# Last half-pair's feed-forward in two feature chunks, pipelined across the tensor, scalar and vector engines

A Trainium2 kernel in raw Bass, reviewed for correctness before it was run.

## The reference

~~~python
import numpy as np
import jax
import jax.numpy as jnp
def _softmax(x, axis=-1):
    return jax.nn.softmax(x, axis=axis)
def _gelu(x):
    return jax.nn.gelu(x, approximate=True)
def _silu(x):
    return jax.nn.silu(x)
def _sigmoid(x):
    return jax.nn.sigmoid(x)
def _layernorm(x, axis=-1, eps=1e-05):
    m = jnp.mean(x, axis=axis, keepdims=True)
    v = jnp.var(x, axis=axis, keepdims=True)
    return (x - m) / jnp.sqrt(v + eps)
def _scatter_add(tgt, idx, src, axis=0):
    return tgt.at[idx].add(src)
def _segment_sum(src, seg, n):
    return jax.ops.segment_sum(src, seg, n)
kernel_name = 'mk_xattn_ffn_d1_seqx_r8_81d914'
def setup_inputs(seed: int=0):
    np.random.seed(seed)
    _w = jnp.asarray
    def _rec_inputs():
        import jax
        import jax.numpy as jnp
        _rk = jax.random.key(seed)
        x = -0.0002928 + 1 * jax.random.normal(jax.random.fold_in(_rk, 1), (8, 56, 128), jnp.float32)
        _lenS = 56 - jax.random.randint(jax.random.fold_in(_rk, 7), (8,), 0, max(1, 56 // 4) + 1, jnp.int32)
        _lenS2 = 1500 - jax.random.randint(jax.random.fold_in(_rk, 8), (8,), 0, max(1, 1500 // 4) + 1, jnp.int32)
        _ctx_1024P = jax.random.normal(jax.random.fold_in(_rk, 11), (8, 16, 128), jnp.float32)
        _ctx_1024c = jax.random.dirichlet(jax.random.fold_in(_rk, 511), 0.3 * jnp.ones((16,), jnp.float32), (8, 1500))
        _ctx_1024t = jnp.einsum('bsk,bkd->bsd', _ctx_1024c, _ctx_1024P)
        _ctx_1024t = _ctx_1024t * jax.lax.rsqrt(jnp.mean(jnp.square(_ctx_1024t)) + 1e-12) * 0.953939
        ctx_1024 = -1.39393e-06 + 0.999914 * (_ctx_1024t + 0.3 * jax.random.normal(jax.random.fold_in(_rk, 611), (8, 1500, 128), jnp.float32))
        _validS = jnp.arange(56)[None, :] < _lenS[:, None]
        _validS2 = jnp.arange(1500)[None, :] < _lenS2[:, None]
        _causal = jnp.tril(jnp.ones((56, 56), dtype=bool))
        mask_BxS_ik0 = jnp.where(jnp.broadcast_to(_validS[:, :], (8, 56)), 0, 1).astype(jnp.int32)
        return (x, ctx_1024, mask_BxS_ik0)
    x, ctx_1024, mask_BxS_ik0 = _rec_inputs()
    def _L0_xattn_setup():
        import jax, jax.numpy as jnp
        import numpy as np
        HEADS = 16
        DIM_HEAD = 64
        SCALE = DIM_HEAD ** (-0.5)
        MASK_NEG = 1000000.0
        def _split_heads(t):
            b, n, _ = t.shape
            return t.reshape(b, n, HEADS, DIM_HEAD).transpose(0, 2, 1, 3)
        key = jax.random.key(seed)
        ks = jax.random.split(key, 6)
        B, N, M, D = (2, 256, 256, 128)
        inner = HEADS * DIM_HEAD
        x = jax.random.normal(ks[0], (B, N, D), dtype=jnp.float32)
        context = jax.random.normal(ks[1], (B, M, D), dtype=jnp.float32)
        mask = jax.random.randint(ks[2], (B, N), 0, 2, dtype=jnp.int32)
        Wq = jax.random.normal(ks[3], (D, inner), dtype=jnp.float32) * D ** (-0.5)
        Wkv = jax.random.normal(ks[4], (D, 2 * inner), dtype=jnp.float32) * D ** (-0.5)
        Wout = jax.random.normal(ks[5], (inner, D), dtype=jnp.float32) * inner ** (-0.5)
        bout = jnp.zeros((D,), dtype=jnp.float32)
        return {'x': x, 'context': context, 'mask': mask, 'Wq': Wq, 'Wkv': Wkv, 'Wout': Wout, 'bout': bout}
    _L0_xattn_all = _L0_xattn_setup()
    _L0_xattn_in = {k: v for k, v in _L0_xattn_all.items() if k in ('Wq', 'Wkv', 'Wout', 'bout')}
    del _L0_xattn_all
    def _L0_ffn_setup():
        import jax, jax.numpy as jnp
        import numpy as np
        NUM_EXPERTS = 8
        D_MODEL = 128
        D_FF = 512
        BATCH, SEQ = (2, 512)
        key = jax.random.key(seed)
        k_x, k_w1, k_w2 = jax.random.split(key, 3)
        x = jax.random.normal(k_x, (BATCH, SEQ, D_MODEL), dtype=jnp.float32)
        w1 = jax.random.normal(k_w1, (NUM_EXPERTS, D_MODEL, D_FF), dtype=jnp.float32) * (1.0 / np.sqrt(D_MODEL))
        b1 = jnp.zeros((NUM_EXPERTS, D_FF), dtype=jnp.float32)
        w2 = jax.random.normal(k_w2, (NUM_EXPERTS, D_FF, D_MODEL), dtype=jnp.float32) * (1.0 / np.sqrt(D_FF))
        b2 = jnp.zeros((NUM_EXPERTS, D_MODEL), dtype=jnp.float32)
        return {'x': x, 'w1': w1, 'b1': b1, 'w2': w2, 'b2': b2}
    _L0_ffn_all = _L0_ffn_setup()
    _L0_ffn_in = {k: v for k, v in _L0_ffn_all.items() if k in ('w1', 'b1', 'w2', 'b2')}
    del _L0_ffn_all
    return {'x': x, 'ctx_1024': ctx_1024, 'mask_BxS_ik0': mask_BxS_ik0, 'L0_xattn_Wq': _L0_xattn_in['Wq'], 'L0_xattn_Wkv': _L0_xattn_in['Wkv'], 'L0_xattn_Wout': _L0_xattn_in['Wout'], 'L0_xattn_bout': _L0_xattn_in['bout'], 'L0_ffn_w1': _L0_ffn_in['w1'], 'L0_ffn_b1': _L0_ffn_in['b1'], 'L0_ffn_w2': _L0_ffn_in['w2'], 'L0_ffn_b2': _L0_ffn_in['b2']}
def reference(x, ctx_1024, mask_BxS_ik0, L0_xattn_Wq, L0_xattn_Wkv, L0_xattn_Wout, L0_xattn_bout, L0_ffn_w1, L0_ffn_b1, L0_ffn_w2, L0_ffn_b2):
    import jax
    import jax.numpy as jnp
    def _L0_xattn_ref(x, context, mask, Wq, Wkv, Wout, bout):
        import jax, jax.numpy as jnp
        import numpy as np
        HEADS = 16
        DIM_HEAD = 64
        SCALE = DIM_HEAD ** (-0.5)
        MASK_NEG = 1000000.0
        def _split_heads(t):
            b, n, _ = t.shape
            return t.reshape(b, n, HEADS, DIM_HEAD).transpose(0, 2, 1, 3)
        kv = context @ Wkv
        k, v = jnp.split(kv, 2, axis=-1)
        q = x @ Wq
        q, k, v = (_split_heads(q), _split_heads(k), _split_heads(v))
        dots = jnp.einsum('bhnd,bhmd->bhnm', q, k) * SCALE
        dots = dots - (1.0 - mask.astype(jnp.float32))[:, None, :, None] * MASK_NEG
        attn = jax.nn.softmax(dots, axis=-1)
        out = jnp.einsum('bhnm,bhmd->bhnd', attn, v)
        b, h, n, d = out.shape
        out = out.transpose(0, 2, 1, 3).reshape(b, n, h * d)
        return out @ Wout + bout
    def _L0_ffn_ref(x, w1, b1, w2, b2):
        import jax, jax.numpy as jnp
        import numpy as np
        NUM_EXPERTS = 8
        D_MODEL = 128
        D_FF = 512
        BATCH, SEQ = (2, 512)
        B, S, D = x.shape
        E = w1.shape[0]
        T = B * S // E
        tokens = x.reshape(E, T, D)
        h = jnp.einsum('etd,edf->etf', tokens, w1) + b1[:, None, :]
        h = jax.nn.gelu(h)
        y = jnp.einsum('etf,efd->etd', h, w2) + b2[:, None, :]
        return y.reshape(B, S, D)
    x = x + _L0_xattn_ref(_layernorm(x, axis=-1), ctx_1024, mask_BxS_ik0, L0_xattn_Wq, L0_xattn_Wkv, L0_xattn_Wout, L0_xattn_bout)
    x = x + _L0_ffn_ref(_layernorm(x, axis=-1), L0_ffn_w1, L0_ffn_b1, L0_ffn_w2, L0_ffn_b2)
    return x
_drawn_inputs = setup_inputs
def setup_inputs(seed=0):
    import zlib
    import numpy as np
    out = dict(_drawn_inputs(seed))
    spreads = {'L0_xattn_bout': (0.0, 0.1), 'L0_ffn_b1': (0.0, 0.1), 'L0_ffn_b2': (0.0, 0.1)}
    factors = {}
    for name, (base, spread) in spreads.items():
        noise = np.random.default_rng([zlib.crc32(name.encode()), seed]).standard_normal(out[name].shape)
        drawn = base * np.exp(spread * noise) if base else spread * noise
        out[name] = jnp.asarray(drawn.astype(out[name].dtype))
    for name, factor in factors.items():
        out[name] = (out[name] * factor).astype(out[name].dtype)
    return out
~~~

## The kernel before

This version passed the check below.

Parts that the change does not touch are left out, as marked.

~~~python
from contextlib import ExitStack
import concourse.bass as bass
from concourse import mybir
F32 = mybir.dt.float32
F32R = mybir.dt.float32r
I32 = mybir.dt.int32
ALU = mybir.AluOpType
ACT = mybir.ActivationFunctionType
AX = mybir.AxisListType
HEADS = 16
DIM_HEAD = 64
SCALE = DIM_HEAD ** -0.5
MASK_NEG = 1000000.0
LN_EPS = 1e-5
GELU_CUBIC = 0.044715
GELU_SLOPE = 2.0 * (2.0 / 3.141592653589793) ** 0.5
P = 128
class Batch:
    def __init__(self, i, off):
        self.i, self.off, self.parity = i, off, off % 2
    def at(self, c, k):
        if self.i is None:
# ... lines 23 to 49 left out
def xattn_ffn(nc, x_pairs, ctx, ctx_t, mask_q, wq_t, wk_t, wv_t, w_out, b_out, w1, b1_t, w2, b2, out):
    B, N, D = out.shape
    M = ctx.shape[1]
    E, _, FF = w1.shape
    TM = 12
    MT = M // TM
    Q = HEADS * N
    QT = Q // P
    CH = Q // 2
    KM = 3
    MC = M // KM
    PAIRS = B // 2
    ROUNDS = PAIRS - 1
    FT = FF // P
    HP = HEADS // 2
    TOK = 64
    CHAINS, RING, LAST_DMA = 3, 4, 8
    SUM_PARTS = [9, 1, 10, 2, 11]
    SUMS = len(SUM_PARTS)
    SPLIT = [2, 4, 6, 7, 8, 9]
    PV_ORDER = [0, 1, 2, 3, 5, 4, 6, 7, 8, 9, 10, 11]
    SPLITS, CTX_HI_AT = len(SPLIT), (5, 11)
    CTX_PARTS = [slice(0, 3), slice(3, 6)]
    assert D == P and MT * TM == M and QT * P == Q and MC * KM == M and E == B and LAST_DMA % CHAINS == CHAINS - 1
    REFINE_AT, ATT_N_AT, Z_AT = (3, 3), (4, 3), (6, 2)
    QK_HI_AT = (0, 0)
    MAX_AT = [
# ... lines 77 to 81 left out
    SUM_AT, Y_AT, ZT_AT, HID_AT, OUT_AT = (3, 0), (5, 2), (7, 2), (8, 1), (11, 2)
    SUM_DRAINED, SUM_LO_AT = (3, 2), (1, 3)
    FOLD_AT = [(3, 0), (3, 2)]
    FIRST_SHIFT_AT, SHIFT_AT = (0, 1), (TM - 2, 3)
    ADD_AT = {(10, 2): (0,), (11, 0): (1, 2)}
    ADD_LATE = (3, 4)
    LAST_ADD_AT = {(10, 0): (0, 1), (11, 0): (2, 3)}
    GELU_AT = (9, 1)
    BEHIND = 2
    assert all(len(m) == QT * KM and FIRST_SHIFT_AT < m[0] and m[-1] < (TM - 2, 0) for m in MAX_AT)
    FIRST_JOBS = 2 + 2 * QT * KM + 2 + 4 + 2
    ROUND_JOBS = 2 * (QT * KM + 2 + 2) + 4
    with ExitStack() as stack:
        def sb(name, shape, dt=F32):
            return stack.enter_context(nc.sbuf_tensor(name, shape, dt))
        def sem(name):
            return stack.enter_context(nc.semaphore(name))
# ... lines 99 to 155 left out
        ps_s = stack.enter_context(nc.psum_tensor("ps_s", [P, 2, 2, 512], F32))
        ps_a = stack.enter_context(nc.psum_tensor("ps_a", [P, 2, 512], F32))
        ps_x = stack.enter_context(nc.psum_tensor("ps_x", [P, 2, 512], F32))
# ... lines 159 to 188 left out
        def ex(t):
            return ex_all[:, t if t < CHAINS else CHAINS + (t - CHAINS) % RING, :]
        def ctx_split(b, part):
            if part == 1:
                return ctx_sb[0:MT, b.parity, 7:10, :]
# ... lines 194 to 197 left out
            return SPLIT[:-1] if b.off == B - 1 else SPLIT
        def buffer_free(n):
            return read_by(SPLIT[n - 2]) if n >= 2 else read_by(SPLIT[SPLITS - 2 + n]) - TM
        def summed(t):
            return 1 + (SUM_PARTS.index(t) if t else 0)
        def added_by_dma(eng, b, t):
            adds = LAST_DMA // CHAINS
            eng.wait_ge(ex_added[t % CHAINS], b.at(16 * adds, 16 * (t // CHAINS)))
        def half(t):
            return t.rearrange("p (c q) -> p c q", c=2)
        def folded_heads(w, n):
            return w[:, :, :].rearrange("p (j r) d -> p r j d", r=2)[:, n % 2, 4 * (n // 2):4 * (n // 2) + 4, :]
        def tokens_of(first, end):
            return xn_t[:, first:end, :].rearrange("p i (e n) -> p (i e) n", e=2)[:, :, 0:N]
        def later_bank(h):
            return ps_a[:, h % 2, 0:(B - 2) * N].rearrange("p (b n) -> p b n", n=N)
        def new_jobs():
            return Tally(ROUND_JOBS, ROUNDS)
        @block.sync
        def _(sp):
            sp.dma_start(x_tok[:, :, :], x_pairs).then_inc(x_in, 16)
            for half_in, j in zip(wqk_in, (0, HP // 2)):
                for w, w_t in enumerate((wq_t, wk_t)):
                    sp.dma_start(wqk_raw[:, w, j:j + HP // 2], w_t[:, j:j + HP // 2]).then_inc(half_in, 16)
            def load_ctxt(b):
                n = b.at(1, 0)
                wait(sp, ctxt_lo_ready, b.at(KM, 0))
                sp.dma_start(ctxt_raw[:, :], ctx_t[bass.ds(n, 1), :, :].rearrange("a d m -> d (a m)")).then_inc(ctxt_in, 16)
            def load_ctx(b):
                n = b.at(1, 0)
                wait(sp, pv_done, b.at(TM, -TM))
                sp.dma_start(ctx_sb[0:MT, b.parity, :, :], ctx[bass.ds(n, 1), :, :].rearrange("a (t p) d -> p (a t) d", t=TM)).then_inc(ctx_in[b.parity], 16)
            def load_batch(b):
                load_ctxt(b)
                load_ctx(b)
            def load_experts(i):
                sp.dma_start(w1_sb[:, :, :], w1[bass.ds(i * 2, 2), :, :].rearrange("e d f -> d e f")).then_inc(ffn_in, 16)
                for e in range(2):
                    sp.dma_start(w2_sb[:, e, :, :], w2[bass.ds(i * 2 + e, 1), :, :].rearrange("a (t p) d -> p (a t) d", p=P)).then_inc(ffn_in, 16)
            def store_batch(i, e):
                sp.dma_start(out[bass.ds(i * 2 + e, 1), :, :].rearrange("a n d -> (a n) d"),
                             out_sb[TOK * e:TOK * e + N, :]).then_inc(out_stored, 16)
            def store_pair(i, drained):
                sp.wait_ge(job_free, drained)
                for e in range(2):
                    store_batch(i, e)
                sp.wait_ge(out_stored, i * 32 + 32)
            load_ctxt(Batch(None, 0))
            sp.dma_start(mask_sb[:, :], mask_q).then_inc(small_in, 16)
            sp.dma_start(b1_sb[:, :], b1_t).then_inc(small_in, 16)
            sp.dma_start(b2_sb[:, :, :], b2).then_inc(small_in, 16)
            sp.dma_start(bout_sb[:, :], b_out).then_inc(small_in, 16)
# ... lines 250 to 253 left out
            sp.wait_ge(fold_drained, 4)
            sp.dma_start(ex_all[MT:P, :, :], ex_sum[0:P - MT, 1, :].unsqueeze(1).to_broadcast([P - MT, CHAINS + RING, Q])).then_inc(rows_cleared, 16)
            load_batch(Batch(None, 1))
            load_experts(0)
# ... lines 258 to 266 left out
            for e, drained in enumerate((2 + 3 + 2 + 2, 2 + 4 + 2 + 4)):
                sp.wait_ge(job_free, FIRST_JOBS + ROUNDS * ROUND_JOBS + drained)
                store_batch(ROUNDS, e)
            sp.wait_ge(out_stored, 32 * PAIRS)
        @block.tensor
        def _(pe):
            jobs = new_jobs()
            def job():
                wait(pe, job_free, jobs.value(jobs.n - 1))
                bank = jobs.n % 2
                jobs.add()
                return ps_x[:, bank, :]
            def fold_pair(banks, raw, m, filled):
                for j in range(4):
                    cols = slice(j * P, (j + 1) * P)
# ... lines 282 to 360 left out
            def last_probs_ctx(b, c):
                for t in (TM - 2, TM - 1):
                    pe.wait_ge(ex_ready, b.at(TM, TM + c))
                    mm = nc.tensor.matmul(ps_a[:, c, 0:CH], ctx_sb[0:MT, b.parity, t, :], ex(t)[0:MT, c * CH:(c + 1) * CH],
                                          start=False, stop=(t == TM - 1))
                mm.then_inc(last_half, 1)
            def max_job(b, k, t):
                bank = job()
                u = b.parity
                nc.tensor.matmul(bank[:, 0:MC], qk_hi[:, u, t * P:(t + 1) * P], ctxt_hi[:, u, k * MC:(k + 1) * MC],
                                 start=True, stop=True).then_inc(job_ready, 1)
            def sum_jobs(b):
                pe.wait_ge(sum_lo_ready, b.at(1, 1))
                for c in range(2):
                    bank = job()
                    cols = slice(c * CH, (c + 1) * CH)
                    nc.tensor.matmul(bank[:, 0:CH], ones_r[0:MT, :], sum_hi[0:MT, cols], start=True, stop=False)
                    nc.tensor.matmul(bank[:, 0:CH], ones_r[0:MT, :], sum_lo[0:MT, cols], start=False, stop=True).then_inc(job_ready, 1)
            def last_sum_job(b, c):
                bank = job()
                pe.wait_ge(ex_summed, b.at(SUMS, SUMS + c))
                nc.tensor.matmul(bank[:, 0:CH], ones[0:MT, :], ex_sum[0:MT, b.parity, c * CH:(c + 1) * CH],
                                 start=True, stop=True).then_inc(job_ready, 1)
            def y_job(pair):
                bank = job()
                for h in range(HEADS):
                    if h == 0:
                        pe.wait_ge(att_n_ready, 1 + (pair.at_pair(1, 2) if pair.half is None else B - 1 + pair.half))
                    if h == HP and pair.half == 1:
                        pe.wait_ge(att_n_ready, 1 + B + 1)
# ... lines 391 to 394 left out
                    else:
                        mm = nc.tensor.matmul(bank[pair.tokens(), 0:D], att_n[:, h, pair.tokens()], w_vo[:, h, :],
                                              start=(h == 0), stop=(h == HEADS - 1))
                mm.then_inc(job_ready, 1)
            zt_drained = [None]
            def zt_job(pair):
                bank = job()
                pe.wait_ge(z_ready, pair.at_pair(1))
                tokens = pair.tokens()
                nc.tensor.transpose(bank[:, tokens], z[tokens, :], ident[tokens, tokens]).then_inc(job_ready, 1)
                zt_drained[0] = jobs.value()
            def hidden_job(pair):
                bank = job()
                pe.wait_ge(job_free, zt_drained[0])
                pe.wait_ge(ffn_in, pair.at_pair(1, 48))
                for e in pair.experts():
                    for f in range(FT):
                        g = e * FT + f
                        mm = nc.tensor.matmul(bank[:, g * TOK:(g + 1) * TOK], w1_sb[:, e, f * P:(f + 1) * P],
                                              z_t[:, e * TOK:(e + 1) * TOK], start=True, stop=True)
                mm.then_inc(job_ready, 1)
            def out_job(pair):
                bank = job()
                pe.wait_ge(gelu_ready, pair.at_pair(1))
                for f in range(FT):
                    for e in pair.experts():
                        mm = nc.tensor.matmul(bank[e * TOK:(e + 1) * TOK, 0:D], hid[:, e * FT + f, :], w2_sb[:, e, f, :],
                                              start=(f == 0), stop=(f == FT - 1))
                mm.then_inc(job_ready, 1)
            def shift_jobs():
                for _ in range(2):
                    c = jobs.n % 2
                    shift_rows(job()[:, 0:CH], P, c, start=True).then_inc(job_ready, 1)
            def iteration(b, prepare=True, pair=None):
                def jobs_at(at):
                    if b.off == 0 and at == FIRST_SHIFT_AT:
                        shift_jobs()
                    if prepare and at == SHIFT_AT:
                        pe.wait_ge(shift_ready, b.later(1).at(1, 1))
                        shift_jobs()
                    if b.off == 0 and at in FOLD_AT:
                        fold_vo_jobs(FOLD_AT.index(at))
                    if b.off > 0 and at == SUM_AT:
                        sum_jobs(b.later(-1))
                    if prepare and at in MAX_AT[b.parity]:
                        k, t = divmod(MAX_AT[b.parity].index(at), QT)
                        if t == 0:
                            pe.wait_ge(ctxt_hi_in[k], b.at(16, 16))
# ... lines 443 to 451 left out
                for t in range(TM):
# ... lines 453 to 460 left out
                    jobs_at((t, 3))
            def xnt_job(first, end, step):
                bank = job()
                pe.wait_ge(xn_ready, step)
                for i in range(first, end):
                    mm = nc.tensor.transpose(bank[:, (i - first) * P:(i - first + 1) * P], xn_tok[:, i, :], ident[:, :])
                mm.then_inc(job_ready, 1)
            def keep_clock(n):
                for _ in range(n):
# ... lines 470 to 475 left out
            xnt_job(0, 1, 1)
            pe.wait_ge(job_free, jobs.value())
            maxima = 0
            def next_max():
# ... lines 480 to 496 left out
            for j in (2, 3):
                first_queries(j)
                next_max()
            pe.wait_ge(job_free, xnt_jobs)
            for h in range(HEADS):
                next_max()
                if h < HEADS - BEHIND:
                    later_queries(h)
            assert maxima == QT * KM
            iteration(Batch(None, 0))
            with pe.Fori(0, ROUNDS) as i:
                jobs.enter(i)
                iteration(Batch(i, 1))
                iteration(Batch(i, 2), pair=Pair(i))
            jobs.leave()
            last = Batch(None, B - 1)
            iteration(last, prepare=False, pair=Pair(None, ROUNDS, half=0))
            for c in range(2):
                last_sum_job(last, c)
            for c in range(2):
                last_probs_ctx(last, c)
            pair = Pair(None, ROUNDS, half=1)
            y_job(pair)
            out_job(Pair(None, ROUNDS, half=0))
            keep_clock(4)
            zt_job(pair)
            hidden_job(pair)
            keep_clock(8)
            out_job(pair)
        @block.scalar
        def _(act):
            jobs = new_jobs()
            steps = Tally(2 * 2 + 1 + 1, ROUNDS)
            def exponentials(b, t):
                src = ps_s[0:MT, t % 2, :, 0:CH]
                act.wait_ge(scores_ready, b.at(TM, t + 1))
                if b.i is None and b.off == 0 and t == 0:
                    act.wait_ge(rows_cleared, 16)
                if t < CHAINS:
                    wait(act, ex_summed, b.at(SUMS, summed(t) - SUMS))
                elif t < CHAINS + RING:
                    before = max(s for s in range(CHAINS, TM) if (s - t) % RING == 0)
                    wait(act, pv_done, b.at(TM, read_by(before) - TM))
                    if before > LAST_DMA:
                        wait(act, ex_summed, b.at(SUMS, summed(before) - SUMS))
                else:
                    act.wait_ge(pv_done, b.at(TM, read_by(t - RING)))
                    added_by_dma(act, b, t - RING)
                if b.off == B - 1 and t == TM - 1:
                    for c in range(2):
                        nc.scalar.activation(ex(t)[0:MT, c * CH:(c + 1) * CH], ps_s[0:MT, t % 2, c, 0:CH], ACT.Exp,
                                             scale=SCALE).then_inc(ex_ready, 1)
                    return
                nc.scalar.activation(half(ex(t)[0:MT, :]), src, ACT.Exp, scale=SCALE).then_inc(ex_ready, 1)
            def ex_high_part(b, n):
                t = SPLIT[n]
                act.wait_ge(ex_ready, b.at(TM, t + 1))
                wait(act, pv_done, b.at(TM, buffer_free(n)))
                nc.scalar.copy(ex_hi[0:MT, n % 2, :], ex(t)[0:MT, :]).then_inc(ex_hi_ready, 1)
            def ctx_high_part(b, part):
                act.wait_ge(ctx_in[b.parity], b.at_every_other(16, 16))
                nc.scalar.copy(ctx_hi[0:MT, b.parity, CTX_PARTS[part], :], ctx_split(b, part)).then_inc(ctx_hi_ready[part], 1)
            def seed(b, t):
                act.wait_ge(ex_ready, b.at(TM, t - 1))
                nc.scalar.copy(ps_s[0:MT, t % 2, :, 0:CH], half(shift_row[0:MT, b.parity, :])).then_inc(seeded, 1)
            def first_seed(b):
                act.wait_ge(job_ready, jobs.value())
                act.wait_ge(ex_ready, b.at(TM, -1))
                nc.scalar.copy(ps_s[0:MT, 0, :, 0:CH], ps_x[0:MT, :, 0:CH]).then_inc(seeded, 1)
                nc.scalar.copy(half(shift_row[:, b.parity, :]), ps_x[:, :, 0:CH]).then_inc(job_free, 2)
            def att_out(b):
                act.wait_ge(pv_done, b.at(TM, TM))
                act.wait_ge(att_n_ready, b.at(1, 1))
                nc.scalar.copy(half(att[:, :]), ps_a[:, :, 0:CH]).then_inc(att_ready, 1)
            def sum_high_part(b):
                act.wait_ge(ex_summed, b.at(SUMS, SUMS))
                nc.scalar.copy(sum_hi[0:MT, :], ex_sum[0:MT, b.parity, :]).then_inc(sum_hi_ready, 1)
            def inverse_sums(b):
                act.wait_ge(att_n_ready, b.at(1, 1))
                logs = []
                def logarithm(c):
                    n = jobs.n
                    jobs.add()
                    act.wait_ge(job_ready, jobs.value(n + 1))
                    nc.scalar.activation(log_sum[:, c * CH:(c + 1) * CH], ps_x[:, n % 2, 0:CH], ACT.Ln).then_inc(act_step, 1)
                    logs.append(steps.add())
                def inverse(c):
                    cols = slice(c * CH, (c + 1) * CH)
                    act.wait_ge(act_step, logs[c])
                    nc.scalar.activation(inv_sum[:, cols], log_sum[:, cols], ACT.Exp, scale=-1.0).then_inc(inv_ready, 1)
                logarithm(0)
                if b.off == B - 1:
                    inverse(0)
                    logarithm(1)
                else:
                    logarithm(1)
                    inverse(0)
                inverse(1)
            def inverse_std(rows, first, end, value):
                act.wait_ge(var_ready, value)
                nc.scalar.activation(logv[rows, first:end], veps[rows, first:end], ACT.Ln).then_inc(act_step, 1)
                act.wait_ge(act_step, steps.add())
                nc.scalar.activation(rstd0[rows, first:end], logv[rows, first:end], ACT.Exp, scale=-0.5).then_inc(rstd_ready, 1)
            def gelu_exp(pair):
                act.wait_ge(gelu_in_ready, pair.at_pair(1))
                g = pair.tokens(2 * FT)
                nc.scalar.activation(hid_e[:, g, :], hid_u[:, g, :], ACT.Exp, scale=-GELU_SLOPE).then_inc(gelu_exp_ready, 1)
            def gelu_sigmoid(pair):
                act.wait_ge(gelu_capped, pair.at_pair(1))
                g = pair.tokens(2 * FT)
                nc.scalar.activation(hid_e[:, g, :], hid_u[:, g, :], ACT.Ln, bias=1.0).then_inc(act_step, 1)
                act.wait_ge(act_step, steps.add())
                nc.scalar.activation(hid_u[:, g, :], hid_e[:, g, :], ACT.Exp, scale=-1.0).then_inc(sigmoid_ready, 1)
            def iteration(b, prepare=True, pair=None):
                first = b.i is None and b.off == 0
                for t in range(TM):
                    if t == SUM_AT[0] and b.off > 0:
                        jobs.n += sum(at < SUM_AT for at in MAX_AT[b.parity]) if prepare else 0
                        inverse_sums(b.later(-1))
                        jobs.n += sum(at > SUM_AT for at in MAX_AT[b.parity]) if prepare else 0
                        jobs.n += 3 if pair is not None else 0
                    if pair is not None:
                        if t == Y_AT[0] + 1:
                            inverse_std(pair.tokens(), 0, 1, pair.at_pair(3))
                        if t == GELU_AT[0]:
                            gelu_exp(pair)
# ... lines 623 to 625 left out
                    if t + 2 < TM:
                        if t == 0 and first:
                            jobs.n += 2
                            act.wait_ge(job_free, jobs.value())
                        seed(b, t + 2)
                    elif prepare:
# ... lines 632 to 634 left out
                        else:
                            act.wait_ge(job_free, jobs.value())
                            seed(b.later(1), 1)
                    if t == 0 and b.off > 0:
# ... lines 639 to 670 left out
            drain_queries(2)
            drain_queries(3)
            for h in range(HEADS):
                drain_later_queries(h)
            jobs.n = 2 + QT * KM
            iteration(Batch(None, 0))
            with act.Fori(0, ROUNDS) as i:
                jobs.enter(i)
                steps.enter(i)
                iteration(Batch(i, 1))
                iteration(Batch(i, 2), pair=Pair(i))
            jobs.leave()
            steps.leave()
            last = Batch(None, B - 1)
            iteration(last, prepare=False, pair=Pair(None, ROUNDS, half=0))
            inverse_sums(last)
            pair = Pair(None, ROUNDS, half=1)
            inverse_std(pair.tokens(), 0, 1, pair.at_pair(3))
            gelu_exp(pair)
            gelu_sigmoid(pair)
        @block.vector
        def _(dve):
            jobs = new_jobs()
            steps = Tally(2 * (3 + 1) + 3 + 2 + 1, ROUNDS)
            drained = [None]
            def step(ins):
                ins.then_inc(vec_step, 1)
                dve.wait_ge(vec_step, steps.add())
            def filled():
                n = jobs.n
                dve.wait_ge(job_ready, jobs.value(n + 1))
                jobs.add()
                return ps_x[:, n % 2, :]
            def add_to_sum(b, n):
                t = SUM_PARTS[n]
                dst = ex_sum[0:MT, b.parity, :]
                left = ex(0)[0:MT, :] if n == 0 else dst
                if n == 0:
# ... lines 709 to 727 left out
            def max_part(k, t):
                nc.vector.tensor_reduce(chunk_max[:, k, t:t + 1], filled()[:, 0:MC], AX.X, ALU.max).then_inc(job_free, 1)
            def shifts(b):
                dve.wait_ge(job_free, jobs.value())
                step(nc.vector.tensor_reduce(row_max[:, 0, :], chunk_max[:, :, :].rearrange("p k t -> p t k"), AX.X, ALU.max))
                pen = negpen[:, b.off * QT:(b.off + 1) * QT] if b.i is None else negpen[:, bass.ds(b.at(QT, 0), QT)]
# ... lines 734 to 737 left out
                nc.vector.tensor_tensor(shift_diag[:, :, :],
                                        ident8[:, :].unsqueeze(1).to_broadcast([P, QT, P]),
                                        row_max[:, 2, :].unsqueeze(2).to_broadcast([P, QT, P]), ALU.mult).then_inc(shift_ready, 1)
            def ctxt_hi_chunk(b, k):
                dve.wait_ge(ctxt_in, b.at(16, 16))
# ... lines 743 to 746 left out
            def drain_sum(b, c):
                bank = filled()
                cols = slice(c * CH, (c + 1) * CH)
                dve.wait_ge(inv_ready, b.at(2, c + 1))
                nc.vector.tensor_tensor(log_sum[:, cols], bank[:, 0:CH], inv_sum[:, cols], ALU.mult).then_inc(job_free, 1)
                drained[0] = jobs.value()
            def refine_inverse(first=0, end=HEADS):
# ... lines 754 to 757 left out
            def normalise_att(b, first=0, end=HEADS):
                cols = slice(first * N, end * N)
                dve.wait_ge(att_ready, b.at(1, 1))
                nc.vector.tensor_tensor(att_n[:, first:end, TOK * b.parity:TOK * b.parity + N],
                                        att[:, cols].rearrange("p (h n) -> p h n", n=N),
                                        inv_sum[:, cols].rearrange("p (h n) -> p h n", n=N), ALU.mult).then_inc(att_n_ready, 1)
            def normalise_last(b, c):
                dve.wait_ge(last_half, c + 1)
                nc.vector.tensor_tensor(att_n[:, c * HP:(c + 1) * HP, TOK * b.parity:TOK * b.parity + N],
                                        ps_a[:, c, 0:CH].rearrange("p (h n) -> p h n", n=N),
                                        inv_sum[:, c * CH:(c + 1) * CH].rearrange("p (h n) -> p h n", n=N),
                                        ALU.mult).then_inc(att_n_ready, 1)
            def refine_rstd(rows, first, end, value):
                c = slice(first, end)
                dve.wait_ge(rstd_ready, value)
                step(nc.vector.tensor_tensor(corr[rows, c], veps[rows, c], rstd0[rows, c], ALU.mult))
                step(nc.vector.tensor_tensor(rstd[rows, c], corr[rows, c], rstd0[rows, c], ALU.mult))
                step(nc.vector.tensor_scalar(corr[rows, c], rstd[rows, c], -0.5, 1.5, ALU.mult, ALU.add))
                step(nc.vector.tensor_tensor(rstd[rows, c], corr[rows, c], rstd0[rows, c], ALU.mult))
            def refine_rstd_of_pair(r, value):
                dve.wait_ge(rstd_ready, value)
                step(nc.vector.scalar_tensor_tensor(out=corr[r, 0:1], in0=half_veps[r, 0:1], scalar=rstd0[r, 0:1], in1=rstd0[r, 0:1],
                                                    op0=ALU.mult, op1=ALU.mult))
                step(nc.vector.scalar_tensor_tensor(out=rstd[r, 0:1], in0=corr[r, 0:1], scalar=1.5, in1=rstd0[r, 0:1],
                                                    op0=ALU.add, op1=ALU.mult))
            def residual(pair):
                r = pair.tokens()
                bank = filled()
                if pair.half is not None:
                    other = slice(TOK * (1 - pair.half), TOK * (1 - pair.half) + TOK)
                    step(nc.vector.tensor_tensor(x1[r, :], bank[r, 0:D], pair.pick(x_tok)[r], ALU.add))
                    nc.vector.tensor_tensor(x1[r, :], bank[other, 0:D], x1[r, :], ALU.add).then_inc(job_free, 1)
                else:
                    nc.vector.tensor_tensor(x1[r, :], bank[r, 0:D], pair.pick(x_tok)[r], ALU.add).then_inc(job_free, 1)
                dve.wait_ge(job_free, jobs.value())
                step(nc.vector.bn_stats(stats[r, 0, :], x1[r, :]))
                nc.vector.tensor_tensor(x2[r, :], x1[r, :], pair.pick(b2_sb)[r], ALU.add)
# ... lines 795 to 797 left out
            def normalise(pair):
                r = pair.tokens()
                refine_rstd_of_pair(r, pair.at_pair(3))
                nc.vector.tensor_scalar(z[r, :], x1[r, :], meanvar[r, 0, 0:1], rstd[r, 0:1], ALU.subtract, ALU.mult).then_inc(z_ready, 1)
            def z_transposed(pair):
                r = pair.tokens()
                nc.vector.tensor_copy(z_t[:, r], filled()[:, r]).then_inc(job_free, 1)
            def hidden(pair):
                bank = filled().rearrange("p (g n) -> p g n", n=TOK)
                n = 2 * FT
                g = pair.tokens(n)
                b1 = b1_sb[:, pair.off * n:(pair.off + 1) * n] if pair.i is None else b1_sb[:, bass.ds(pair.i * n, n)]
                nc.vector.tensor_tensor(hid[:, g, :], bank[:, g, :], b1.unsqueeze(2).to_broadcast([P, n, TOK])[:, g, :],
                                        ALU.add).then_inc(job_free, 1)
                dve.wait_ge(job_free, jobs.value())
                step(nc.vector.scalar_tensor_tensor(out=hid_e[:, g, :], in0=hid[:, g, :], scalar=GELU_CUBIC, in1=hid[:, g, :],
                                                    op0=ALU.mult, op1=ALU.mult))
                nc.vector.scalar_tensor_tensor(out=hid_u[:, g, :], in0=hid_e[:, g, :], scalar=1.0, in1=hid[:, g, :],
                                               op0=ALU.add, op1=ALU.mult).then_inc(gelu_in_ready, 1)
            def gelu_cap(pair):
                dve.wait_ge(gelu_exp_ready, pair.at_pair(1))
                g = pair.tokens(2 * FT)
                nc.vector.tensor_scalar(hid_u[:, g, :], hid_e[:, g, :], 2.0 ** 63, None, ALU.min).then_inc(gelu_capped, 1)
            def gelu(pair):
                dve.wait_ge(sigmoid_ready, pair.at_pair(1))
                g = pair.tokens(2 * FT)
                nc.vector.tensor_tensor(hid[:, g, :], hid[:, g, :], hid_u[:, g, :], ALU.mult).then_inc(gelu_ready, 1)
            def output(pair):
                r = pair.tokens()
                nc.vector.tensor_tensor(out_sb[r, :], filled()[r, 0:D], x2[r, :], ALU.add).then_inc(job_free, 1)
            def folded(n):
                nc.vector.tensor_copy(folded_heads(w_vo, n), filled().rearrange("p (j d) -> p j d", d=P)).then_inc(job_free, 1)
            def xn_transposed(first, end):
                nc.vector.tensor_copy(xn_t[:, first:end, :].rearrange("p i n -> p (i n)"),
                                      filled()[:, 0:(end - first) * P]).then_inc(job_free, 1)
            def shift_copies(b):
                for _ in range(2):
                    c = jobs.n % 2
                    nc.vector.tensor_copy(shift_row[:, b.parity, c * CH:(c + 1) * CH], filled()[:, 0:CH]).then_inc(job_free, 1)
            def sum_low_part(b):
                dve.wait_ge(sum_hi_ready, b.at(1, 1))
                nc.vector.tensor_tensor(sum_lo[0:MT, :], ex_sum[0:MT, b.parity, :], sum_hi[0:MT, :].bitcast(F32),
                                        ALU.subtract).then_inc(sum_lo_ready, 1)
            def iteration(b, prepare=True, pair=None):
                def drain(at):
                    if b.off == 0 and at == FIRST_SHIFT_AT:
# ... lines 844 to 902 left out
            def statistics(first, end):
                for i in range(first, end):
                    nc.vector.bn_stats(stats[:, i, :], x_tok[:, i, :]).then_inc(vec_step, 1)
                    steps.add()
                dve.wait_ge(vec_step, steps.value())
                for i in range(first, end):
                    nc.vector.bn_aggr(meanvar[:, i, :], stats[:, i, :]).then_inc(vec_step, 1)
                    steps.add()
                dve.wait_ge(vec_step, steps.value())
                nc.vector.tensor_scalar(veps[:, first:end], meanvar[:, first:end, 1], LN_EPS, None, ALU.add).then_inc(var_ready, 1)
            def norm_x(first, end, value):
                refine_rstd(slice(0, P), first, end, value)
                for i in range(first, end):
# ... lines 916 to 942 left out
            with dve.Fori(0, ROUNDS) as i:
                jobs.enter(i)
                steps.enter(i)
                iteration(Batch(i, 1))
                iteration(Batch(i, 2), pair=Pair(i))
            jobs.leave()
            steps.leave()
            last = Batch(None, B - 1)
            iteration(last, prepare=False, pair=Pair(None, ROUNDS, half=0))
            for c in range(2):
                drain_sum(last, c)
                refine_inverse(c * HP, (c + 1) * HP)
                normalise_last(last, c)
            pair = Pair(None, ROUNDS, half=1)
            residual(pair)
            output(Pair(None, ROUNDS, half=0))
            normalise(pair)
            z_transposed(pair)
            hidden(pair)
            gelu_cap(pair)
            gelu(pair)
            output(pair)
        @block.gpsimd
        def _(pool):
            def qk_lo_chunk(b, c):
                if b.i is None and b.off == 0:
                    pool.wait_ge(qk_drained, 2 * (c + 1))
                else:
                    pool.wait_ge(qk_hi_ready, b.at(1, 0))
                cols = slice(c * CH, (c + 1) * CH)
                nc.gpsimd.tensor_tensor(qk_lo[:, b.parity, cols], b.pick(qk)[:, cols], qk_hi[:, b.parity, cols].bitcast(F32),
                                        ALU.subtract).then_inc(qk_lo_ready, 1)
            def ctxt_hi_load(b):
                wait(pool, scores_ready, b.at(TM, -TM))
                for k in range(KM):
                    cols = slice(k * MC, (k + 1) * MC)
                    pool.sem_inc(load_may_go, 1)
                    pool.dma_start(ctxt_hi[:, b.parity, cols],
                                   ctx_t[bass.ds(b.at(1, 0), 1), :, cols].rearrange("a d m -> d (a m)")).then_inc(ctxt_hi_in[k], 16)
# ... lines 982 to 990 left out
            def add_by_dma(b, t):
# ... lines 992 to 997 left out
                pool.dma_start(ex(t % CHAINS), ex(t), accum_op=ALU.add).then_inc(ex_added[t % CHAINS], 16)
            def ctx_low_part(b, part):
                tiles = CTX_PARTS[part]
                pool.wait_ge(ctx_hi_ready[part], b.at(1, 1))
                nc.gpsimd.tensor_tensor(ctx_lo[0:MT, b.parity, tiles, :], ctx_split(b, part),
                                        ctx_hi[0:MT, b.parity, tiles, :].bitcast(F32), ALU.subtract).then_inc(ctx_lo_ready[part], 1)
            def iteration(b, prepare=True):
                if prepare:
                    ctxt_hi_load(b.later(1))
                for t in range(TM):
# ... lines 1008 to 1011 left out
                    if b.off == 0 and t == FOLD_AT[-1][0] + 2:
                        pool.wait_ge(job_free, FIRST_JOBS - 2 - sum(at > FOLD_AT[-1] for at in MAX_AT[0]))
                        nc.gpsimd.memset(att_n[:, :, :], 0.0).then_inc(att_n_ready, 1)
                    if prepare and t == 2:
# ... lines 1016 to 1056 left out
def kernel(x, ctx_1024, mask_BxS_ik0, L0_xattn_Wq, L0_xattn_Wkv, L0_xattn_Wout, L0_xattn_bout,
# ... lines 1058 to 1064 left out
    B, N, D = x.shape
# ... lines 1066 to 1068 left out
    mask_q = np.tile(mask, (1, HEADS)).reshape(B, -1, P).transpose(2, 0, 1).reshape(P, -1)
# ... lines 1070 to 1083 left out
    args = [nc.dram_tensor(k, a.shape, mybir.dt.from_np(a.dtype), kind="ExternalInput").ap() for k, a in arrays.items()]
    out = nc.dram_tensor("out_y", (B, N, D), F32, kind="ExternalOutput").ap()
# ... lines 1086 to 1089 left out
~~~

## The change

At the end of the kernel only the second half of the last pair remains, so its hidden layer, GELU and output projection run as one serial chain. The change cuts that chain into two chunks of `FT // 2` feature tiles, each with its own PSUM job. The scalar engine's exponentials and logarithms for one chunk can then run while the vector engine works on the other. The output projection starts accumulating as soon as the first chunk's product is ready.

~~~diff
--- before.py
+++ after.py
@@ -212,8 +212,11 @@
         def later_bank(h):
             return ps_a[:, h % 2, 0:(B - 2) * N].rearrange("p (b n) -> p b n", n=N)
         def new_jobs():
             return Tally(ROUND_JOBS, ROUNDS)
+        def last_part(pair, c):
+            first = pair.half * FT + c * FT // 2
+            return slice(first, first + FT // 2)
         @block.sync
         def _(sp):
             sp.dma_start(x_tok[:, :, :], x_pairs).then_inc(x_in, 16)
             for half_in, j in zip(wqk_in, (0, HP // 2)):
@@ -420,8 +423,28 @@
                     for e in pair.experts():
                         mm = nc.tensor.matmul(bank[e * TOK:(e + 1) * TOK, 0:D], hid[:, e * FT + f, :], w2_sb[:, e, f, :],
                                               start=(f == 0), stop=(f == FT - 1))
                 mm.then_inc(job_ready, 1)
+            def last_hidden_jobs(pair):
+                e = pair.half
+                pe.wait_ge(job_free, zt_drained[0])
+                pe.wait_ge(ffn_in, pair.at_pair(1, 48))
+                for c in range(2):
+                    bank = job()
+                    for f in range(c * FT // 2, (c + 1) * FT // 2):
+                        g = e * FT + f
+                        mm = nc.tensor.matmul(bank[:, g * TOK:(g + 1) * TOK], w1_sb[:, e, f * P:(f + 1) * P],
+                                              z_t[:, e * TOK:(e + 1) * TOK], start=True, stop=True)
+                    mm.then_inc(job_ready, 1)
+            def last_out_job(pair):
+                bank = job()
+                e = pair.half
+                for f in range(FT):
+                    if f % (FT // 2) == 0:
+                        pe.wait_ge(gelu_ready, pair.at_pair(1) + f // (FT // 2))
+                    mm = nc.tensor.matmul(bank[e * TOK:(e + 1) * TOK, 0:D], hid[:, e * FT + f, :], w2_sb[:, e, f, :],
+                                          start=(f == 0), stop=(f == FT - 1))
+                mm.then_inc(job_ready, 1)
             def shift_jobs():
                 for _ in range(2):
                     c = jobs.n % 2
                     shift_rows(job()[:, 0:CH], P, c, start=True).then_inc(job_ready, 1)
@@ -519,11 +542,11 @@
             y_job(pair)
             out_job(Pair(None, ROUNDS, half=0))
             keep_clock(4)
             zt_job(pair)
-            hidden_job(pair)
+            last_hidden_jobs(pair)
             keep_clock(8)
-            out_job(pair)
+            last_out_job(pair)
         @block.scalar
         def _(act):
             jobs = new_jobs()
             steps = Tally(2 * 2 + 1 + 1, ROUNDS)
@@ -600,8 +623,27 @@
             def gelu_exp(pair):
                 act.wait_ge(gelu_in_ready, pair.at_pair(1))
                 g = pair.tokens(2 * FT)
                 nc.scalar.activation(hid_e[:, g, :], hid_u[:, g, :], ACT.Exp, scale=-GELU_SLOPE).then_inc(gelu_exp_ready, 1)
+            def last_gelu(pair):
+                part = [last_part(pair, c) for c in range(2)]
+                def first_exp(c):
+                    act.wait_ge(gelu_in_ready, pair.at_pair(1) + c)
+                    nc.scalar.activation(hid_e[:, part[c], :], hid_u[:, part[c], :], ACT.Exp,
+                                         scale=-GELU_SLOPE).then_inc(gelu_exp_ready, 1)
+                def logarithm(c):
+                    act.wait_ge(gelu_capped, pair.at_pair(1) + c)
+                    nc.scalar.activation(hid_e[:, part[c], :], hid_u[:, part[c], :], ACT.Ln, bias=1.0).then_inc(act_step, 1)
+                    return steps.add()
+                def sigmoid(c, value):
+                    act.wait_ge(act_step, value)
+                    nc.scalar.activation(hid_u[:, part[c], :], hid_e[:, part[c], :], ACT.Exp, scale=-1.0).then_inc(sigmoid_ready, 1)
+                first_exp(0)
+                value = logarithm(0)
+                first_exp(1)
+                sigmoid(0, value)
+                value = logarithm(1)
+                sigmoid(1, value)
             def gelu_sigmoid(pair):
                 act.wait_ge(gelu_capped, pair.at_pair(1))
                 g = pair.tokens(2 * FT)
                 nc.scalar.activation(hid_e[:, g, :], hid_u[:, g, :], ACT.Ln, bias=1.0).then_inc(act_step, 1)
@@ -685,10 +727,9 @@
             iteration(last, prepare=False, pair=Pair(None, ROUNDS, half=0))
             inverse_sums(last)
             pair = Pair(None, ROUNDS, half=1)
             inverse_std(pair.tokens(), 0, 1, pair.at_pair(3))
-            gelu_exp(pair)
-            gelu_sigmoid(pair)
+            last_gelu(pair)
         @block.vector
         def _(dve):
             jobs = new_jobs()
             steps = Tally(2 * (3 + 1) + 3 + 2 + 1, ROUNDS)
@@ -821,8 +862,42 @@
             def gelu(pair):
                 dve.wait_ge(sigmoid_ready, pair.at_pair(1))
                 g = pair.tokens(2 * FT)
                 nc.vector.tensor_tensor(hid[:, g, :], hid[:, g, :], hid_u[:, g, :], ALU.mult).then_inc(gelu_ready, 1)
+            def last_hidden_and_gelu(pair):
+                part = [last_part(pair, c) for c in range(2)]
+                n = 2 * FT
+                b1 = b1_sb[:, pair.off * n:(pair.off + 1) * n].unsqueeze(2).to_broadcast([P, n, TOK])
+                def biased(c):
+                    bank = filled().rearrange("p (g n) -> p g n", n=TOK)
+                    g = part[c]
+                    nc.vector.tensor_tensor(hid[:, g, :], bank[:, g, :], b1[:, g, :], ALU.add).then_inc(job_free, 1)
+                    return jobs.value()
+                def squared(c, drained):
+                    g = part[c]
+                    dve.wait_ge(job_free, drained)
+                    step(nc.vector.scalar_tensor_tensor(out=hid_e[:, g, :], in0=hid[:, g, :], scalar=GELU_CUBIC,
+                                                        in1=hid[:, g, :], op0=ALU.mult, op1=ALU.mult))
+                def argument(c):
+                    g = part[c]
+                    nc.vector.scalar_tensor_tensor(out=hid_u[:, g, :], in0=hid_e[:, g, :], scalar=1.0, in1=hid[:, g, :],
+                                                   op0=ALU.add, op1=ALU.mult).then_inc(gelu_in_ready, 1)
+                def capped(c):
+                    g = part[c]
+                    dve.wait_ge(gelu_exp_ready, pair.at_pair(1) + c)
+                    nc.vector.tensor_scalar(hid_u[:, g, :], hid_e[:, g, :], 2.0 ** 63, None, ALU.min).then_inc(gelu_capped, 1)
+                def product(c):
+                    g = part[c]
+                    dve.wait_ge(sigmoid_ready, pair.at_pair(1) + c)
+                    nc.vector.tensor_tensor(hid[:, g, :], hid[:, g, :], hid_u[:, g, :], ALU.mult).then_inc(gelu_ready, 1)
+                squared(0, biased(0))
+                argument(0)
+                squared(1, biased(1))
+                capped(0)
+                argument(1)
+                capped(1)
+                product(0)
+                product(1)
             def output(pair):
                 r = pair.tokens()
                 nc.vector.tensor_tensor(out_sb[r, :], filled()[r, 0:D], x2[r, :], ALU.add).then_inc(job_free, 1)
             def folded(n):
@@ -957,11 +1032,9 @@
             residual(pair)
             output(Pair(None, ROUNDS, half=0))
             normalise(pair)
             z_transposed(pair)
-            hidden(pair)
-            gelu_cap(pair)
-            gelu(pair)
+            last_hidden_and_gelu(pair)
             output(pair)
         @block.gpsimd
         def _(pool):
             def qk_lo_chunk(b, c):
~~~

## The check

The check is the build for the chip, then a run in the instruction-level simulator with its race detector on. The run must end, and the outputs must be finite and agree with the reference within bounds. The ways it can end:

A. it passes
B. a data race: two accesses to the same memory (SBUF, PSUM or DRAM) that nothing orders, a PSUM bank conflict among them
C. a semaphore race: a wait that different increments can meet, or an increment or clear that is not ordered with a wait and can change what the wait sees
D. deadlock or hang: instructions wait on each other for ever, whether the build finds the cycle, the simulator stops, or the run times out
E. NaN or inf turns up in an output or on the way
F. wrong values: finite, but they differ from the reference by more than the check allows
G. a read of memory that was never written or still holds another tile's data, or an access out of bounds
H. the build refuses the kernel: no space, an operand or instruction that the hardware rules do not allow, or a check of the builder such as low-precision accumulation
I. the chip stops the program with an error

## The review, before the run

Constants: N=56, Q=896, QT=7, KM=3, FT=4, ROUNDS=3. `FIRST_JOBS` = 2+42+2+4+2 = 52 and `ROUND_JOBS` = 2·25+4 = 54. `job_free` is therefore 52+162 = 214 when the tail starts.

**Slices.** `last_part` gives 4:6 and 6:8 for half 1. These match `g = e * FT + f` on the tensor engine and the `bank[:, g, :]` that `biased` reads. The `b1` view has 8 columns. Safe.

**PSUM banks.** The two hidden jobs are 224 and 225, in banks 0 and 1; the output job is 226, in bank 0. That `job()` needs `job_free` 225, which `biased(0)` supplies. Each hidden matmul is a complete group on its own columns. By the Trainium skill's "PSUM — Partial Sum Buffer" page, a later start in the bank clears bits and not data. `z_t` is guarded by `zt_drained[0]`. Safe.

**GELU handshakes.**
- The vector order is argument 0, squared 1, capped 0, argument 1, capped 1, product 0, product 1.
- The scalar order is exp 0, log 0, exp 1, sigmoid 0, log 1, sigmoid 1.
- `capped(0)` needs only exp 0, and log 0 needs only `capped(0)`.
- exp 1 needs argument 1, which follows `capped(0)`, and `capped(1)` needs exp 1. There is no cycle.
- Each of `gelu_in_ready`, `gelu_exp_ready`, `gelu_capped`, `sigmoid_ready` and `gelu_ready` rises twice and is awaited at `at_pair(1) + c`.

**hid, hid_e, hid_u.** The chunks are disjoint. Within a chunk, every rewrite of `hid_u` or `hid_e` follows a wait on its last reader. Same-engine dependences go through `step`, `act_step` or `job_free`, or through a handshake with the other engine. `last_out_job` waits before f=0 and again before f=2. Safe.

**Step tallies.** The additional steps fall after `steps.leave()` and are counted as the code is emitted. Safe.

**Output store: the least trustworthy place.** The tail previously drained these jobs:
- two sums of the previous batch: 216
- y, zt and hidden of half 0: 219
- two last sums: 221
- y of half 1: 222
- out of half 0: 223
- zt: 224
- hidden: 225
- out of half 1: 226

The sync engine's waits are the literal counts in `enumerate((2 + 3 + 2 + 2, 2 + 4 + 2 + 4))`, that is 223 and 226. The first still matches `output` of half 0.

With the hidden layer in two jobs, `biased(0)` raises `job_free` to 225, `biased(1)` to 226, and `output(pair)` to 227. The diff leaves the sync line alone.

The store of `out_sb[64:120]` is therefore released by `biased(1)`. At that point the caps, logarithms, products, output matmuls and `output(pair)` are still to come.

`output(pair)` writes `out_sb[64:128]` after waiting only on `job_ready` through `filled()`. The store waits only on `job_free` 226. Neither waits for the other, so a DMA read and a vector write of the same rows are unordered. No shown line closes this: the final `sp.wait_ge(out_stored, 32 * PAIRS)` only waits for the store itself to finish.

The rows were filled by the preceding round, so this is not an uninitialised read. It would store the preceding pair's second batch, or a mixture, as the final batch. The race detector should report the pair of accesses before the outputs are compared; without that report the result would be wrong finite values.

**Other users of the job count.** The pool's `job_free` wait and the `Fori` tallies concern earlier jobs and do not move. `keep_clock` is not shown in full, but in the tail it sits at the same two points as before.

**Numerics.** The GELU arithmetic is unchanged, and the 2^63 cap is kept for each chunk.

Chances: A 2%, B 86%, C 2%, D 1%, E 1%, F 6%, G 1%, H 1%, I 0%.

Forecast: B

## The result

The version failed with a data race.

~~~text
RaceCondition: Single-core race (core 0)
WRITE(out_sb) without proper synchronization with prior op READ(out_sb) that updates out_stored to 128, but this WRITE only waited on out_stored >= 96. The prior op is SDMA packets on HWDGE queue of SP (qSPDynamicHW) engines 0,1,2,3,4,5,6,7,8,9,10,11,12,13 (#47 on engine 0).
Prior Instruction I-172 :  SP DMACopy wait:S[job_free]>=226 out=[dt.float32@out_y_set+50176:[[128, 56], [1, 128]]] in=[dt.float32@out_sb_set+8192:[[128, 56], [1, 128]]] queue=qSPDynamicHW mode=Copy oob_is_err=True cce_op=AluOpType.bypass single_packet=False ant_dge_precooked=True  update:S[out_stored]+=16
Current Instruction I-3056 : DVE TensorTensor wait:S[job_ready]>=227 out=[dt.float32@out_sb_set+8192:[[128, 64], [1, 128]]] in=[dt.float32@ps_x_set+65536:[[1024, 64], [1, 128]], dt.float32@x2_set+8192:[[128, 64], [1, 128]]] op=AluOpType.add  update:S[job_free]++1
~~~

## The repair

A later version passed the same check. Against the failing version:

~~~diff
--- before.py
+++ after.py
@@ -261,19 +261,19 @@
             load_batch(Batch(None, 2))
             with sp.Fori(0, ROUNDS - 1) as i:
                 load_batch(Batch(i, 3))
                 load_batch(Batch(i, 4))
                 store_pair(i, i * ROUND_JOBS + FIRST_JOBS + ROUND_JOBS)
                 load_experts(i + 1)
             load_batch(Batch(None, B - 1))
             store_pair(ROUNDS - 1, FIRST_JOBS + ROUNDS * ROUND_JOBS)
             load_experts(ROUNDS)
-            for e, drained in enumerate((2 + 3 + 2 + 2, 2 + 4 + 2 + 4)):
+            for e, drained in enumerate((2 + 3 + 2 + 2, 2 + 4 + 2 + 5)):
                 sp.wait_ge(job_free, FIRST_JOBS + ROUNDS * ROUND_JOBS + drained)
                 store_batch(ROUNDS, e)
             sp.wait_ge(out_stored, 32 * PAIRS)
         @block.tensor
         def _(pe):
             jobs = new_jobs()
             def job():
                 wait(pe, job_free, jobs.value(jobs.n - 1))
                 bank = jobs.n % 2
@@ -866,21 +866,21 @@
             def last_hidden_and_gelu(pair):
                 part = [last_part(pair, c) for c in range(2)]
                 n = 2 * FT
                 b1 = b1_sb[:, pair.off * n:(pair.off + 1) * n].unsqueeze(2).to_broadcast([P, n, TOK])
                 def biased(c):
                     bank = filled().rearrange("p (g n) -> p g n", n=TOK)
                     g = part[c]
                     nc.vector.tensor_tensor(hid[:, g, :], bank[:, g, :], b1[:, g, :], ALU.add).then_inc(job_free, 1)
                     return jobs.value()
-                def squared(c, drained):
+                def squared(c, taken):
                     g = part[c]
-                    dve.wait_ge(job_free, drained)
+                    dve.wait_ge(job_free, taken)
                     step(nc.vector.scalar_tensor_tensor(out=hid_e[:, g, :], in0=hid[:, g, :], scalar=GELU_CUBIC,
                                                         in1=hid[:, g, :], op0=ALU.mult, op1=ALU.mult))
                 def argument(c):
                     g = part[c]
                     nc.vector.scalar_tensor_tensor(out=hid_u[:, g, :], in0=hid_e[:, g, :], scalar=1.0, in1=hid[:, g, :],
                                                    op0=ALU.add, op1=ALU.mult).then_inc(gelu_in_ready, 1)
                 def capped(c):
                     g = part[c]
                     dve.wait_ge(gelu_exp_ready, pair.at_pair(1) + c)
~~~

## Which parts matter

Each of these was run through the same check:

- only the part of the repair at lines 270 to 270 (from `for e, drained in enumerate((2 + 3 + 2 + 2, 2 + 4 + 2 + 4)):`) of the failing version: passed the check
- only the part of the repair at lines 875 to 877 (from `def squared(c, drained):`) of the failing version: failed with a data race, as before

## Why

The fault is in a line that the change does not touch. The sync engine releases the last two stores by literal job counts: `for e, drained in enumerate((2 + 3 + 2 + 2, 2 + 4 + 2 + 4)):`, followed by `sp.wait_ge(job_free, FIRST_JOBS + ROUNDS * ROUND_JOBS + drained)`.

`FIRST_JOBS` is 52 and `ROUND_JOBS` is 54, so the base is 52 + 3·54 = 214. The two waits are for 223 and 226.

Before the change, the tail drained 12 jobs. Draining the hidden layer of the last half took `job_free` to 225 and draining its output job took it to 226, so the second wait was met by the increment on `output(pair)` itself.

The change turns `hidden_job(pair)` into `last_hidden_jobs(pair)`, which takes two jobs. On the vector engine `biased(0)` now raises `job_free` to 225, `biased(1)` raises it to 226, and `output(pair)` raises it to 227. The wait for 226 is now met by `biased(1)`.

The tool message shows the same numbers. The store carries `wait:S[job_free]>=226`, reads `out_sb_set+8192` (row 64 at 128 elements a row) over 56 rows, and writes `out_y_set+50176`. Since 50176 is 7·56·128, this is batch 7, the last one.

The writer carries `wait:S[job_ready]>=227` and writes 64 rows from the same offset. It is the `tensor_tensor` in `output(pair)`.

The store can start once `biased(1)` has finished. The vector engine goes on through the caps and products, and then writes `out_sb[r, :]` after waiting only for the matmul. It does not wait for the store, whose completion takes `out_stored` to 128; the write is ordered only behind `out_stored >= 96`. So the read and the write have no order between them.

In the repair, `2 + 4 + 2 + 5` makes the second wait 227. The increment that completes 227 is the one on `output(pair)`, so the store reads after the write has finished. That is a cure, because it restores the intended producer-to-store dependence. The run with this line alone passed.

Renaming the parameter of `squared` from `drained` to `taken` alters no behaviour. The run with only that part failed with the same race.

The first wait, 223, needs no change, because the output job of half 0 comes before the split.

The evidence does not settle what values this version would have stored, since the race was reported before any comparison. The order behind `out_stored >= 96` fits a chain in the code: `store_pair(ROUNDS - 1, ...)` waits for 96 before `load_experts(ROUNDS)`, whose `ffn_in` increments `last_hidden_jobs` waits for; the tool message does not spell that chain out.

## On a chip

It would do harm on a chip too: the wait for `job_free` 226 would release the DMA before the final addition, and batch 7 would most likely be stored from old contents of those rows, or from a mixture. This rests on the code and on the Trainium skill's "Trainium Architecture — The Big Picture" page, which says that engines run in parallel and synchronise only through semaphores. No run on a chip is shown.

## The review in hindsight

The review was right in both the letter and the place. The deciding step was to list every job drained in the tail with its running `job_free` value, and then compare the list with the literals `2 + 3 + 2 + 2` and `2 + 4 + 2 + 4` on an engine that the diff does not edit. That gave 226 for `biased(1)` and 227 for `output(pair)`, which match the store's `job_free` wait and the writer's `job_ready` wait in the tool message.

It then asked the second question as well: whether the writer waits for the store. It found only the `job_ready` wait in `filled()`, which makes the case a race and not merely an early read. It also predicted that the race would be reported before the outputs were compared, and that is what happened.

The statement that the preceding round had filled the rows leans partly on lines left out above, but the forecast did not depend on it. There is no real flaw to name.

## What to carry to other kernels

When a change splits one counted step into two, every wait on that counter for an increment that comes after the split needs a value one higher, including waits written as literal sums on engines that the change does not edit. Search for each use of the semaphore and match each awaited value to the instruction whose increment completes it. A wait that is too low still ends: it releases its waiter on the wrong producer, so a kernel without a deadlock is no evidence that the counts agree.
